# A change to a kernel

A Trainium2 kernel in Tile for eight cores. Each change is traced through the code before it is run; then its result is given, and at the end why.

## The inputs

From the reference program:

~~~python
kernel_name = 'mk_macaron_d1_jaxref_r8_e4ce5d'
~~~

The reference program's inputs, by name, type and shape, before any split over the cores:

~~~text
L0_attn_x: bfloat16 [2, 512, 256]
L0_attn_ln1_g: bfloat16 [256]
L0_attn_ln1_b: bfloat16 [256]
L0_attn_ln2_g: bfloat16 [256]
L0_attn_ln2_b: bfloat16 [256]
L0_attn_tm_decay: bfloat16 [256]
L0_attn_tm_first: bfloat16 [256]
L0_attn_tm_mk: bfloat16 [1, 1, 256]
L0_attn_tm_mv: bfloat16 [1, 1, 256]
L0_attn_tm_mr: bfloat16 [1, 1, 256]
L0_attn_Wk: bfloat16 [256, 256]
L0_attn_Wv: bfloat16 [256, 256]
L0_attn_Wr: bfloat16 [256, 256]
L0_attn_Wo: bfloat16 [256, 256]
L0_attn_cm_mk: bfloat16 [1, 1, 256]
L0_attn_cm_mr: bfloat16 [1, 1, 256]
L0_attn_Wkey: bfloat16 [1024, 256]
L0_attn_Wval: bfloat16 [256, 1024]
L0_attn_Wcr: bfloat16 [256, 256]
L0_ffn_router_w: bfloat16 [8, 256]
L0_ffn_shared_gate: bfloat16 [176, 256]
L0_ffn_shared_up: bfloat16 [176, 256]
L0_ffn_shared_down: bfloat16 [256, 176]
L0_ffn_w_gate: bfloat16 [8, 176, 256]
L0_ffn_w_up: bfloat16 [8, 176, 256]
L0_ffn_w_down: bfloat16 [8, 256, 176]
~~~

## The kernel

This version passes the check below.

~~~python
import concourse.bass as bass
from concourse import mybir
from concourse.libnrt import PhysicalAddress, get_dma_mask_from_physical, logical_to_physical_core_id
BF = mybir.dt.bfloat16
F32 = mybir.dt.float32
ALU = mybir.AluOpType
ACT = mybir.ActivationFunctionType
EPS = 1e-5
NT = 130
T1 = 129
LN_SET = "abs_reciprocal_sqrt_and_small"
EXP_SET = "exp_and_others"
def input_shard_spec():
    one = (("core_a", "core_b", "hbm"), None, None)
    return {"L0_ffn_w_down": one, "L0_ffn_w_up": one}
def kernel(tc, ins, outs):
    nc = tc.nc
    out = outs[0]
    with (
        tc.sbuf_pool(name="sb", bufs=1) as sb,
        tc.tile_pool(name="pT", bufs=3, space=bass.MemoryType.PSUM) as ppT,
        tc.tile_pool(name="pG", bufs=2, space=bass.MemoryType.PSUM) as ppG,
        tc.tile_pool(name="pU", bufs=2, space=bass.MemoryType.PSUM) as ppU,
        tc.tile_pool(name="pA", bufs=1, space=bass.MemoryType.PSUM) as ppA,
    ):
        _emit(tc, nc, ins, out, sb, ppT, ppG, ppU, ppA)
def _emit(tc, nc, ins, out, sb, ppT, ppG, ppU, ppA):
    every = [sb.tile(s, BF, name=f"every{i}")[:] for i, s in enumerate(([128, 4, 256], [64, 4, 256], [64, 4, 256]))]
    with tc.manual_schedule():
        _compute(tc, nc, ins, out, every, sb, ppT, ppG, ppU, ppA)
def _compute(tc, nc, ins, out, every, sb, ppT, ppG, ppU, ppA):
    V, S, P, PE, SP = nc.vector, nc.scalar, nc.gpsimd, nc.tensor, nc.sync
    x_rows = ins["L0_attn_x"].rearrange("b t h -> (b t) h")
    def T(shape, name, dt=F32):
        return sb.tile(shape, dt, name=name)
    idf = T([128, 128], "idf")
    idb = T([128, 128], "idb", BF)
    wg_n = T([128, 11, 256], "wg_n", BF)
    wu_n = T([88, 2, 256], "wu_n", BF)
    wuT = T([128, 8, 16, 11, 2], "wuT", BF)
    wd_n = T([128, 2, 176], "wd_n", BF)
    wdT = T([128, 11, 256], "wdT", BF)
    sg_n = T([88, 2, 256], "sg_n", BF)
    su_n = T([88, 2, 256], "su_n", BF)
    sd_n = T([128, 2, 176], "sd_n", BF)
    xn = T([128, 2, 256], "xn", BF)
    hm = T([128, 1], "hm")
    rw_n = T([8, 256], "rw_n", BF)
    wg_dr = ins["L0_ffn_w_gate"].rearrange("e i h -> (e i) h").rearrange("(p n) h -> p n h", n=11)
    pid = SP.partition_id()
    S.preload_act_table_set(LN_SET)
    V.memset(xn[:, 1, :], 0.0)
    P.memset(idf[:], 1.0)
    P.affine_select(out=idf[:], in_=idf[:], pattern=[[-1, 128]], compare_op=ALU.is_equal, fill=0.0, base=0, channel_multiplier=1)
    gather = tc.collective(replica_groups=[list(range(8))], shared_outs=[wuT[:], wdT[:], *every], sems=5)
    cc = gather.__enter__()
    P.dma_start(out=rw_n[:], in_=ins["L0_ffn_router_w"][:])
    P.dma_start(out=wg_n[:, 7:11], in_=wg_dr[:, 7:11])
    S.dma_start(out=wu_n[:], in_=ins["L0_ffn_w_up"].rearrange("o (k p) h -> p (o k) h", k=2))
    S.dma_start(out=wd_n[:], in_=ins["L0_ffn_w_down"].rearrange("e (p c) i -> p (e c) i", c=2))
    S.dma_start(out=wg_n[:, 0:3], in_=wg_dr[:, 0:3])
    SP.dma_start(out=xn[:, 0, :], in_=x_rows[bass.ds(pid * 128, 128), :])
    SP.dma_start(out=xn[0:2, 1, :], in_=x_rows[bass.ds((pid * 128 + 1022) % 1024, 2), :])
    SP.dma_start(out=wg_n[:, 3:7], in_=wg_dr[:, 3:7])
    PN = ["ln1_g", "ln1_b", "ln2_g", "ln2_b", "tm_mk", "tm_mv", "tm_mr", "cm_mk", "cm_mr"]
    NP = len(PN)
    pr = T([NP, 256], "pr", BF)
    for i, k in enumerate(PN):
        a = ins["L0_attn_" + k]
        SP.dma_start(out=pr[i : i + 1, :], in_=a.rearrange("a b h -> (a b) h") if len(a.shape) == 3 else a[:].unsqueeze(0))
    tfr = T([1, 256], "tfr", BF)
    SP.dma_start(out=tfr[:], in_=ins["L0_attn_tm_first"][:].unsqueeze(0))
    sq_n, sqT = {}, {}
    for k in ("Wk", "Wr", "Wv", "Wo", "Wcr"):
        sq_n[k] = T([128, 2, 256], "n_" + k, BF)
        sqT[k] = T([128, 2, 128, 2], k + "T", BF)
    key_n = T([128, 8, 256], "key_n", BF)
    val_n = T([128, 2, 1024], "val_n", BF)
    for k in ("Wk", "Wr", "Wv", "Wo"):
        SP.dma_start(out=sq_n[k][:], in_=ins["L0_attn_" + k].rearrange("(p c) h -> p c h", c=2))
    SP.dma_start(out=key_n[:], in_=ins["L0_attn_Wkey"].rearrange("(p n) h -> p n h", n=8))
    SP.dma_start(out=sq_n["Wcr"][:], in_=ins["L0_attn_Wcr"].rearrange("(p c) h -> p c h", c=2))
    SP.dma_start(out=val_n[:], in_=ins["L0_attn_Wval"].rearrange("(p c) i -> p c i", c=2))
    wz = T([128, 256], "wz", BF)
    V.memset(wz[:], 0.0)
    epsc = T([128, 2], "epsc")
    V.memset(epsc[:, 0:1], EPS)
    V.memset(epsc[:, 1:2], EPS * EPS)
    ones = T([128, 128], "ones", BF)
    V.memset(ones[:], 1.0 / 256)
    one_r = T([1, T1], "one_r", BF)
    V.memset(one_r[:], 1.0)
    V.tensor_copy(out=idb[:], in_=idf[:])
    hmt = T([128, 8], "hmt")
    V.memset(hmt[:], 1.0)
    V.memset(hmt[:, 0::4], 0.0)
    vpid = V.partition_id()
    V.tensor_copy(out=hm[:], in_=hmt[:, bass.ds(vpid, 1)])
    def keep_warm(k, pool=ppT, tag="T"):
        w = pool.tile([128, 256], F32, name="warm", tag=tag)
        for i in range(k):
            PE.matmul(w[:], lhsT=wz[:, 0:128], rhs=wz[:], start=True, stop=True)
    def evac(eng, dst, src, scale=None):
        if eng is V:
            if scale is None:
                V.tensor_copy(out=dst, in_=src)
            else:
                V.tensor_scalar(out=dst, in0=src, scalar1=scale, scalar2=None, op0=ALU.mult)
        else:
            S.activation(out=dst, in_=src, func=ACT.Copy, scale=1.0 if scale is None else scale)
    wgT = T([128, 11, 128, 2], "wgT", BF)
    wuo = T([128, 176, 2], "wuo", BF)
    sT = T([128, 4, 88, 2], "sT", BF)
    sdT = T([88, 2, 2, 128], "sdT", BF)
    wdo = T([128, 2, 2, 88], "wdo", BF)
    wds = T([88, 2, 256], "wds", BF)
    keyT = T([128, 8, 128, 2], "keyT", BF)
    valT = T([128, 4, 2, 128, 2], "valT", BF)
    def words(ap):
        return ap.bitcast(F32)
    def t_w(nats, dst, eng, rows=128, pool=ppT, tag="T"):
        ps = pool.tile([128, 4, 128], F32, name="psW", tag=tag)
        for i, nat in enumerate(nats):
            PE.transpose(out=ps[:, i, 0:rows], in_=nat, identity=idf[0:rows, 0:rows])
        return lambda: evac(eng, dst, ps[:, 0 : len(nats), 0:rows])
    def flat(a):
        return words(a.rearrange("p n q c -> p n (q c)"))
    def t_gu(nat, dst, n0, n1, eng):
        return t_w([words(nat[:, n, :]) for n in range(n0, n1)], flat(dst[:, n0:n1]), eng)
    def t_sh(eng):
        return t_w([words(nat[:, n, :]) for nat in (sg_n, su_n) for n in range(2)], flat(sT[:]), eng, 88)
    def t_down():
        for c in range(2):
            V.tensor_copy(out=wdo[:, c].rearrange("p k (j n) -> p k j n", n=11), in_=wd_n[:, c].rearrange("p (j k n) -> p k j n", k=2, n=11))
        ps = ppG.tile([88, 2, 256], BF, name="psD", tag="G")
        for k in range(2):
            for c in range(2):
                PE.transpose(out=ps[:, k, c * 128 : (c + 1) * 128], in_=wdo[:, c, k, :], identity=idb[:])
        return lambda: evac(S, wds[:], ps[:], scale=0.25)
    def t_up():
        ps = ppA.tile([128, 2, 88], F32, name="psU", tag="a0")
        for k in range(2):
            PE.transpose(out=ps[:, k, :], in_=words(wu_n[:, k, :]), identity=idf[0:88, 0:88])
        S.activation(out=words(wuo[:].rearrange("p i c -> p (i c)")), in_=ps[:].rearrange("p k i -> p (k i)"), func=ACT.Copy)
    def send_up():
        inc = cc.remote_dma_broadcast_einops(wuT[:].rearrange("p e j n c -> p e (j n c)"), wuo[:].rearrange("p i c -> p (i c)"), remote_sem=cc.sems[1], repeat="R p f -> S p R f")
        cc.wait_inc(cc.sems[1], inc, acquire=[wuT[:]])
    def send_down():
        inc = 0
        for k in range(2):
            inc += cc.remote_dma_broadcast_einops(wdT[k::2], wds[:, k, :], remote_sem=cc.sems[0], repeat="R (j n) f -> S (R j) n f", sizes={"n": 11})
        cc.wait_inc(cc.sems[0], inc, acquire=[wdT[:]])
    def t_sd(eng):
        ps = ppT.tile([128, 8, 128], BF, name="psT", tag="T")
        for n in range(2):
            for c in range(2):
                PE.transpose(out=ps[0:88, n * 2 + c, :], in_=sd_n[:, c, n::2], identity=idb[:])
        return lambda: evac(eng, sdT[:].rearrange("p n c q -> p (n c) q"), ps[0:88, 0:4, :], scale=0.25)
    def down_w(n):
        return wdT[:, n, :] if n < 11 else sdT[:, n - 11].rearrange("p c q -> p (c q)")
    def t_sq(k, eng):
        return t_w([words(sq_n[k][:, n, :]) for n in range(2)], flat(sqT[k][:]), eng)
    def t_key(h, eng):
        return t_w([words(key_n[:, n, :]) for n in range(h * 4, h * 4 + 4)], flat(keyT[:, h * 4 : h * 4 + 4]), eng)
    def t_val(h, eng):
        nats = [words(val_n[:, c, :])[:, m::4] for m in (2 * h, 2 * h + 1) for c in range(2)]
        return t_w(nats, flat(valT[:, 2 * h : 2 * h + 2].rearrange("p m c q e -> p (m c) q e")), eng)
    hid1 = T([128, 13, NT], "hid1", BF)
    hid2 = T([128, 13, 128], "hid2", BF)
    tnh = T([128, 13, NT], "tnh", BF)
    class Hidden:
        def __init__(self, n0, n1, z, t, hid):
            self.n0, self.n1, self.z, self.t, self.hid = n0, n1, z, t, hid
            self.p = 88 if n0 >= 11 else 128
        def w(self, up, n):
            if n >= 11:
                return sT[:, 2 * up + n - 11]
            if up:
                return wuT[:, :, :, n, :].rearrange("p e j c -> p (e j) c")
            return wgT[:, n]
        def mm(self, up):
            pool, tag = (ppU, "U") if up else (ppG, "G")
            ps = pool.tile([128, 512 // self.t, self.t], F32, name="up" if up else "gp", tag=tag)
            for n in range(self.n0, self.n1):
                for c in range(2):
                    PE.matmul(ps[0 : self.p, n - self.n0, :], lhsT=self.w(up, n)[:, :, c], rhs=self.z(c), start=(n == self.n0 and c == 0), stop=(n == self.n1 - 1 and c == 1), skip_group_check=True)
            return ps[0 : self.p, 0 : self.n1 - self.n0, :]
        def gate(self):
            self.g = self.mm(0)
        def up(self):
            self.u = self.mm(1)
        def tanh(self):
            self.th = tnh[0 : self.p, self.n0 : self.n1, 0 : self.t]
            S.activation(out=self.th, in_=self.g, func=ACT.Tanh, scale=0.5)
        def glu(self):
            self.hd = self.hid[0 : self.p, self.n0 : self.n1, :]
            V.scalar_tensor_tensor(out=self.hd, in0=self.th, scalar=1.0, in1=self.u, op0=ALU.add, op1=ALU.mult)
        def comb(self, cc, eng):
            eng.tensor_tensor(out=self.hd, in0=self.hd, in1=cc.unsqueeze(1).to_broadcast([128, self.n1 - self.n0, self.t]), op=ALU.mult)
    st = T([128, 2, 6], "st")
    mv = T([128, 2, 2], "mv")
    r0 = T([128, 2], "r0")
    m256 = T([128, 2], "m256")
    zt = T([128, 2, 256], "zt", BF)
    id2 = T([128, 128], "id2", BF)
    rwb = T([128, 8, 2], "rwb", BF)
    xT = T([128, NT, 2], "xT", BF)
    zb1 = T([128, NT, 2], "zb1", BF)
    GR = ((0, 128, slice(2, NT)), (1, 2, slice(0, 2)))
    def t_x(nat, name):
        ps = ppA.tile([128, NT], F32, name=name, tag="a0")
        for g, k, cols in GR:
            PE.transpose(out=ps[:, cols], in_=words(nat[0:k, g, :]), identity=idf[0:k, 0:k])
        return ps[:]
    def rsqrt(r, var):
        S.activation(out=r, in_=var, func=ACT.Abs_reciprocal_sqrt, bias=epsc[:, 0:1])
    keep_warm(11)
    t_up()
    send_up()
    P.dma_start(out=sg_n[:], in_=ins["L0_ffn_shared_gate"].rearrange("(p n) h -> p n h", n=2))
    P.dma_start(out=su_n[:], in_=ins["L0_ffn_shared_up"].rearrange("(p n) h -> p n h", n=2))
    e_d = t_down()
    P.dma_start(out=sd_n[:], in_=ins["L0_ffn_shared_down"].rearrange("(p c) i -> p c i", c=2))
    keep_warm(3)
    xps = t_x(xn, "xps")
    for g in (0, 1):
        V.bn_stats(out=st[:, g, :], in_=xn[:, g, :])
    for g in (0, 1):
        V.bn_aggr(out=mv[:, g, :], in_=st[:, g, :])
    rsqrt(r0[:], mv[:, :, 1])
    e_g0 = t_gu(wg_n, wgT, 0, 3, S)
    V.tensor_copy(out=words(xT[:].rearrange("p t c -> p (t c)")), in_=xps)
    V.tensor_scalar(out=m256[:], in0=mv[:, :, 0], scalar1=-256.0, scalar2=None, op0=ALU.mult)
    e_g0()
    e_d()
    S.preload_act_table_set(EXP_SET)
    rps = ppU.tile([128, 8], F32, name="rps", tag="U")
    PE.transpose(out=rps[:], in_=words(rw_n[:]), identity=idf[0:8, 0:8])
    e_g1 = t_gu(wg_n, wgT, 3, 7, V)
    keep_warm(1)
    for g in (0, 1):
        V.tensor_scalar(out=zt[:, g, :], in0=xn[:, g, :], scalar1=mv[:, g, 0:1], scalar2=r0[:, g : g + 1], op0=ALU.subtract, op1=ALU.mult)
    V.tensor_copy(out=words(rwb[:].rearrange("p e c -> p (e c)")), in_=rps[:])
    P.tensor_scalar(out=id2[:], in0=idb[:], scalar1=2.0, scalar2=None, op0=ALU.mult)
    send_down()
    zps = t_x(zt, "zps")
    e_g2 = t_gu(wg_n, wgT, 7, 11, S)
    V.tensor_copy(out=words(zb1[:].rearrange("p t c -> p (t c)")), in_=zps)
    e_g1()
    def bcast8(a, p, gs):
        return a.to_broadcast([p, gs, 8])
    H = [Hidden(n0, n1, lambda c: zb1[:, :, c], NT, hid1) for n0, n1 in ((0, 3), (3, 6), (6, 9), (9, 11), (11, 13))]
    lc = T([128, 2, 8], "lc")
    mx = T([128, 2, 8], "mx")
    ls = T([128, 2, 8], "ls")
    sl = T([128, 2, 8], "sl")
    ex = T([128, 2, 8], "ex")
    sm = T([128, 2], "sm")
    H[0].gate()
    H[0].tanh()
    e_g2()
    lg1 = ppU.tile([128, 3, 8], F32, name="lg1", tag="U")
    for c in range(2):
        PE.matmul(lg1[:, 2, :], lhsT=ones[:], rhs=rwb[:, :, c], start=(c == 0), stop=False, skip_group_check=True)
    for g in range(2):
        for c in range(2):
            PE.matmul(lg1[:, g, :], lhsT=xT[:, 2 - 2 * g : NT - 2 * g, c], rhs=rwb[:, :, c], start=False, stop=(g == 1 and c == 1), skip_group_check=True)
    for g in range(2):
        V.tensor_scalar(out=lc[:, g, :], in0=lg1[:, 2, :], scalar1=m256[:, g : g + 1], scalar2=None, op0=ALU.mult)
    V.tensor_tensor(out=lc[:], in0=lc[:], in1=lg1[:, 0:2, :], op=ALU.add)
    H[1].gate()
    H[1].tanh()
    for g in range(2):
        V.max(out=mx[:, g, :], in_=lc[:, g, :])
    H[0].up()
    V.tensor_tensor(out=ls[:], in0=lc[:], in1=bcast8(mx[:, :, 0:1], 128, 2), op=ALU.subtract)
    V.tensor_tensor(out=sl[:], in0=lc[:], in1=bcast8(mx[:, :, 1:2], 128, 2), op=ALU.is_ge)
    H[0].glu()
    H[1].up()
    for g in range(2):
        S.activation(out=ex[:, g, :], in_=ls[:, g, :], func=ACT.Exp, scale=r0[:, g : g + 1], accum_out=sm[:, g : g + 1])
    H[2].gate()
    H[2].tanh()
    H[1].glu()
    e_s = t_sh(S)
    e_s()
    V.reciprocal(out=sm[:], in_=sm[:])
    V.tensor_tensor(out=ex[:], in0=ex[:], in1=sl[:], op=ALU.mult)
    cb1 = T([128, 2, 8, 16], "cb1", BF)
    for g, k, cols in GR:
        V.tensor_scalar(out=cb1[0:k, g], in0=ex[0:k, g].unsqueeze(2).to_broadcast([k, 8, 16]), scalar1=sm[0:k, g : g + 1], scalar2=None, op0=ALU.mult)
    H[3].gate()
    H[3].tanh()
    H[2].up()
    hzT = T([128, 2, NT], "hzT")
    xzT = T([128, 2, NT], "xzT")
    P.tensor_scalar(out=hzT[:], in0=zb1[:].rearrange("p t c -> p c t"), scalar1=0.5, scalar2=None, op0=ALU.mult)
    P.tensor_tensor(out=xzT[:], in0=hzT[:], in1=xT[:].rearrange("p t c -> p c t"), op=ALU.add)
    d1 = [p.tile([128, NT], F32, name=f"d1{t}", tag=t)[:] for p, t in ((ppA, "a0"), (ppT, "T"))]
    c1p = ppT.tile([128, NT], F32, name="c1p", tag="T")
    for g, k, cols in GR:
        PE.matmul(c1p[:, cols], lhsT=cb1[0:k, g].rearrange("p e q -> p (e q)"), rhs=idb[0:k, 0:k], start=(g == 0), stop=(g == 1), skip_group_check=True)
    H[2].glu()
    c1 = T([128, NT], "c1", BF)
    V.tensor_copy(out=c1[:], in_=c1p[:])
    H[4].gate()
    H[4].tanh()
    H[0].comb(c1[:], P)
    H[3].up()
    e_sd = t_sd(S)
    e_sd()
    H[1].comb(c1[:], V)
    H[3].glu()
    H[4].up()
    H[2].comb(c1[:], V)
    H[3].comb(c1[:], V)
    H[4].glu()
    pps = ppT.tile([128, 16], F32, name="pps", tag="T")
    PE.transpose(out=pps[:, 0:NP], in_=words(pr[:]), identity=idf[0:NP, 0:NP])
    S.preload_act_table_set(LN_SET)
    pf = T([128, 2, NP], "pf")
    nb = T([128, 2, 2], "nb")
    hm1 = T([128, 1], "hm1")
    V.tensor_copy(out=pf[:], in_=pps[:, 0:NP].bitcast(BF).rearrange("p (n c) -> p c n", c=2))
    def spread(j, t, name):
        w = T([128, 2, t], name, BF)
        P.tensor_copy(out=w[:], in_=pf[:, :, j : j + 1].to_broadcast([128, 2, t]))
        return w
    P.tensor_scalar(out=hm1[:], in0=hm[:, 0:1], scalar1=-1.0, scalar2=None, op0=ALU.add)
    for i in range(2):
        P.tensor_scalar(out=nb[:, :, i], in0=pf[:, :, 1 + 2 * i], scalar1=hm1[:, 0:1], scalar2=None, op0=ALU.mult)
    b1t = spread(1, T1, "b1t")
    mkt = spread(4, T1, "mkt")
    mrt = spread(6, T1, "mrt")
    g1t = spread(0, NT, "g1t")
    P.tensor_scalar(out=g1t[:, :, 0:2], in0=g1t[:, :, 0:2], scalar1=hm[:, 0:1], scalar2=None, op0=ALU.mult)
    mvt = spread(5, T1, "mvt")
    def down1(ns, cs=(0, 1)):
        for n in ns:
            for c in cs:
                p = 88 if n >= 11 else 128
                PE.matmul(d1[c], lhsT=down_w(n)[:, c * 128 : (c + 1) * 128], rhs=hid1[0:p, n, :], start=n == 3, stop=n == 12)
    down1((3, 4, 5, 0, 1, 2))
    down1((6, 7, 8, 9, 10, 11, 12), (0,))
    down1((6, 7, 8, 9, 10, 11, 12), (1,))
    def bc2(r, t):
        return r.unsqueeze(1).to_broadcast([128, 2, t])
    def mean_mm(sp, src):
        for c in range(2):
            PE.matmul(sp, lhsT=ones[:], rhs=src[:, c, :], start=(c == 0), stop=(c == 1))
    def scale_shift(dg, r, i, t, k, name):
        h = T([128, 2, t], name, BF)
        for j in range(k):
            V.scalar_tensor_tensor(out=h[:, :, j : j + 1], in0=dg[:, :, j : j + 1], scalar=r[:, j : j + 1], in1=nb[:, :, i : i + 1], op0=ALU.mult, op1=ALU.add)
        V.tensor_tensor(out=h[:, :, k:t], in0=dg[:, :, k:t], in1=bc2(r[:, k:t], t - k), op=ALU.mult)
        dh = T([128, 2, t - 1], name + "d", BF)
        V.tensor_tensor(out=dh[:], in0=h[:, :, 1:t], in1=h[:, :, 0 : t - 1], op=ALU.subtract)
        return h, dh
    def mix(dh, m, t, name, eng=V):
        u = T([128, 2, t], name, BF)
        eng.tensor_tensor(out=u[:], in0=dh[:, :, 0:t], in1=m[:, :, 0:t], op=ALU.mult)
        return u
    def proj(ps, wT, n0, nb_, src, t, start=False, stop=False, hs=(0, 1)):
        for hc in hs:
            for j in range(nb_):
                PE.matmul(ps[:, j, :], lhsT=wT[:, n0 + j, :, hc], rhs=src[:, hc, 0:t], start=(start and j == 0 and hc == 0), stop=(stop and j == nb_ - 1 and hc == 1), skip_group_check=True)
    d1b = T([128, 2, NT], "d1b", BF)
    sq1 = T([128, 2, NT], "sq1", BF)
    for c in range(2):
        V.tensor_tensor(out=d1b[:, c], in0=d1[c], in1=xzT[:, c], op=ALU.add)
        V.tensor_tensor(out=sq1[:, c], in0=d1b[:, c], in1=d1b[:, c], op=ALU.mult)
    e_k = t_sq("Wk", S)
    e_r = t_sq("Wr", V)
    spm = ppG.tile([128, NT], F32, name="spm", tag="G")
    spq = ppU.tile([128, NT], F32, name="spq", tag="U")
    mean_mm(spm[:], d1b)
    e_k()
    e_r()
    m2 = T([128, NT], "m2")
    S.activation(out=m2[:], in_=spm[:], func=ACT.Square)
    mean_mm(spq[:], sq1)
    e_v = t_sq("Wv", S)
    e_o = t_sq("Wo", S)
    va = T([128, NT], "va")
    V.tensor_tensor(out=va[:], in0=spq[:], in1=m2[:], op=ALU.subtract)
    rc = T([128, NT], "rc", BF)
    ry = T([128, NT], "ry")
    S.activation(out=rc[:], in_=va[:], func=ACT.Abs_reciprocal_sqrt, scale=1.0 + EPS, bias=epsc[:, 1:2])
    rsqrt(ry[:], va[:])
    S.preload_act_table_set(EXP_SET)
    e_v()
    dc1 = T([128, 2, NT], "dc1", BF)
    dg1 = T([128, 2, NT], "dg1", BF)
    V.tensor_tensor(out=dc1[:], in0=d1b[:], in1=bc2(spm[:], NT), op=ALU.subtract)
    V.tensor_tensor(out=dg1[:], in0=dc1[:], in1=g1t[:], op=ALU.mult)
    kp = ppG.tile([128, 2, T1], F32, name="kp", tag="G")
    rp = ppU.tile([128, 2, T1], F32, name="rp", tag="U")
    vp = ppG.tile([128, 2, T1], F32, name="vp", tag="G")
    for j in range(2):
        PE.matmul(kp[:, j, :], lhsT=tfr[0:1, j::2], rhs=one_r[:], start=(j == 0), stop=False, skip_group_check=True)
    proj(kp, sqT["Wk"], 0, 2, b1t, T1)
    proj(rp, sqT["Wr"], 0, 2, b1t, T1, start=True)
    h1, dh1 = scale_shift(dg1, rc, 0, NT, 2, "h1")
    proj(vp, sqT["Wv"], 0, 2, b1t, T1, start=True)
    proj(kp, sqT["Wk"], 0, 2, h1, T1)
    proj(rp, sqT["Wr"], 0, 2, h1, T1)
    proj(vp, sqT["Wv"], 0, 2, h1, T1)
    uk = mix(dh1, mkt, T1, "uk")
    uv = mix(dh1, mvt, T1, "uv", P)
    ur = mix(dh1, mrt, T1, "ur")
    proj(kp, sqT["Wk"], 0, 2, uk, T1, stop=True)
    proj(rp, sqT["Wr"], 0, 2, ur, T1, stop=True)
    proj(vp, sqT["Wv"], 0, 2, uv, T1, stop=True)
    nm = T([128, 2, T1], "nm")
    V.tensor_scalar(out=nm[:], in0=kp[:], scalar1=1e38, scalar2=0.0, op0=ALU.add, op1=ALU.min)
    e2 = T([128, 2, T1], "e2", BF)
    e2r = T([128, 2, T1], "e2r", BF)
    ev = T([128, 2, T1], "ev", BF)
    tr = T([128, 2, T1], "tr")
    S.activation(out=tr[:], in_=rp[:], func=ACT.Tanh, scale=0.5)
    S.activation(out=e2[:], in_=nm[:], func=ACT.Exp)
    S.activation(out=e2r[:], in_=nm[:], func=ACT.Exp, scale=-1.0)
    e_o()
    e_key0 = t_key(0, S)
    e_key0()
    S.preload_act_table_set(LN_SET)
    y = T([128, 2, T1], "y", BF)
    P.tensor_tensor(out=y[:], in0=dc1[:, :, 1:NT], in1=bc2(ry[:, 1:NT], T1), op=ALU.mult)
    b2t = spread(3, T1, "b2t")
    mxt = spread(7, 128, "mxt")
    g2t = spread(2, T1, "g2t")
    P.tensor_scalar(out=g2t[:, :, 0:1], in0=g2t[:, :, 0:1], scalar1=hm[:, 0:1], scalar2=None, op0=ALU.mult)
    mct = spread(8, 128, "mct")
    qv = T([128, 2, T1], "qv", BF)
    V.scalar_tensor_tensor(out=qv[:], in0=tr[:], scalar=1.0, in1=vp[:], op0=ALU.add, op1=ALU.mult)
    V.tensor_tensor(out=ev[:], in0=e2[:], in1=e2r[:], op=ALU.mult)
    s1 = T([128, 2, T1], "s1", BF)
    V.tensor_tensor(out=s1[:], in0=qv[:], in1=ev[:], op=ALU.mult)
    e_key1 = t_key(1, V)
    e_key1()
    d2 = ppU.tile([128, 2, T1], F32, name="d2", tag="U")
    for c in range(2):
        PE.matmul(d2[:, c, :], lhsT=id2[:], rhs=y[:, c, :], start=(c == 0), stop=False, skip_group_check=True)
    e_cr = t_sq("Wcr", V)
    for c in range(2):
        for ci in range(2):
            PE.matmul(d2[:, c, :], lhsT=sqT["Wo"][:, c, :, ci], rhs=s1[:, ci, :], start=False, stop=(c == 1 and ci == 1), skip_group_check=True)
    d2b = T([128, 2, T1], "d2b", BF)
    sq2 = T([128, 2, T1], "sq2", BF)
    V.tensor_scalar(out=d2b[:], in0=d2[:], scalar1=0.5, scalar2=None, op0=ALU.mult)
    V.tensor_tensor(out=sq2[:], in0=d2b[:], in1=d2b[:], op=ALU.mult)
    spm2 = ppG.tile([128, T1], F32, name="spm2", tag="G")
    spq2 = ppU.tile([128, T1], F32, name="spq2", tag="U")
    e_val0 = t_val(0, V)
    KG = ((0, 2), (2, 5), (5, 8))
    kkp = [p.tile([128, 4, 128], F32, name="kkp", tag=t) for p, t in ((ppG, "G"), (ppT, "T"), (ppG, "G"))]
    proj(kkp[0], keyT, 0, KG[0][1], b2t, 128, start=True, hs=(0,))
    mean_mm(spm2[:], d2b)
    proj(kkp[0], keyT, 0, KG[0][1], b2t, 128, hs=(1,))
    m22 = T([128, T1], "m22")
    S.activation(out=m22[:], in_=spm2[:], func=ACT.Square)
    mean_mm(spq2[:], sq2)
    e_cr()
    va2 = T([128, T1], "va2")
    r2 = T([128, T1], "r2", BF)
    V.tensor_tensor(out=va2[:], in0=spq2[:], in1=m22[:], op=ALU.subtract)
    rsqrt(r2[:], va2[:])
    S.preload_act_table_set(EXP_SET)
    dc2 = T([128, 2, T1], "dc2", BF)
    dg2 = T([128, 2, T1], "dg2", BF)
    V.tensor_tensor(out=dc2[:], in0=d2b[:], in1=bc2(spm2[:], T1), op=ALU.subtract)
    V.tensor_tensor(out=dg2[:], in0=dc2[:], in1=g2t[:], op=ALU.mult)
    rs = ppA.tile([128, 256], F32, name="rs", tag="a0")
    for c in range(2):
        for i, (b, o) in enumerate(((d1b, 2), (d2b, 1))):
            PE.matmul(rs[:, c * 128 : (c + 1) * 128], lhsT=b[:, c, o : o + 128], rhs=idb[:], start=(c == 0 and i == 0), stop=(c == 1 and i == 1), skip_group_check=True)
    crp = ppU.tile([128, 256], F32, name="crp", tag="U")
    def proj_cr(src, start=False, stop=False):
        for hc in range(2):
            PE.matmul(crp[:], lhsT=src[:, hc, 0:128], rhs=sqT["Wcr"][:, :, :, hc].rearrange("p n q -> p (n q)"), start=(start and hc == 0), stop=(stop and hc == 1))
    proj(kkp[1], keyT, 2, 3, b2t, 128, start=True)
    proj_cr(b2t, start=True)
    e_val1 = t_val(1, S)
    proj(kkp[2], keyT, 5, 3, b2t, 128, start=True)
    h2, dh2 = scale_shift(dg2, r2, 1, T1, 1, "h2")
    ukk = mix(dh2, mxt, 128, "ukk")
    xkk = T([128, 2, 128], "xkk", BF)
    V.tensor_tensor(out=xkk[:], in0=h2[:, :, 0:128], in1=ukk[:], op=ALU.add)
    ucr = mix(dh2, mct, 128, "ucr", P)
    e_val0()
    e_val1()
    kk = T([128, 8, 128], "kk", BF)
    tk = T([128, 8, 128], "tk", BF)
    proj(kkp[0], keyT, 0, 2, h2, 128)
    proj_cr(h2)
    proj(kkp[0], keyT, 0, 2, ukk, 128, stop=True)
    proj(kkp[1], keyT, 2, 3, xkk, 128, stop=True)
    proj(kkp[2], keyT, 5, 3, xkk, 128, stop=True)
    proj_cr(ucr, stop=True)
    for (n0, n1), ps in zip(KG, kkp):
        S.activation(out=tk[:, n0:n1], in_=ps[:, 0 : n1 - n0], func=ACT.Tanh, scale=0.5)
    tcr = T([128, 256], "tcr")
    S.activation(out=tcr[:], in_=crp[:], func=ACT.Tanh, scale=0.5)
    S.preload_act_table_set(LN_SET)
    kvp = [p.tile([128, 128], F32, name="kvp" + t, tag=t)[:] for p, t in ((ppU, "U"), (ppT, "T"))]
    def val(c, ns):
        for n in ns:
            PE.matmul(kvp[c], lhsT=kk[:, n, :], rhs=valT[:, n // 2, c, :, n % 2], start=(n == 0), stop=(n == 7))
    for (n0, n1), ps in zip(KG, kkp):
        V.scalar_tensor_tensor(out=kk[:, n0:n1], in0=tk[:, n0:n1], scalar=1.0, in1=ps[:, 0 : n1 - n0], op0=ALU.add, op1=ALU.mult)
    for ns in ((0, 1), (2, 3, 4), (5, 6, 7)):
        for c in range(2):
            val(c, ns)
    skv = T([128, 256], "skv")
    x3 = T([128, 256], "x3")
    st3 = T([128, 2, 6], "st3")
    mv3 = T([128, 2], "mv3")
    hs = [slice(0, 128), slice(128, 256)]
    for i, q in enumerate(hs):
        V.scalar_tensor_tensor(out=skv[:, q], in0=tcr[:, q], scalar=1.0, in1=kvp[i], op0=ALU.add, op1=ALU.mult)
    for q in hs:
        V.scalar_tensor_tensor(out=x3[:, q], in0=skv[:, q], scalar=0.25, in1=rs[:, q], op0=ALU.mult, op1=ALU.add)
    for i, q in enumerate(hs):
        V.bn_stats(out=st3[:, i, :], in_=x3[:, q])
    keep_warm(16)
    V.bn_aggr(out=mv3[:], in_=st3[:].rearrange("p a b -> p (a b)"))
    r3 = T([128, 1], "r3")
    rsqrt(r3[:], mv3[:, 1:2])
    S.preload_act_table_set(EXP_SET)
    xc = T([128, 256], "xc", BF)
    V.tensor_scalar(out=xc[:], in0=x3[:], scalar1=mv3[:, 0:1], scalar2=None, op0=ALU.subtract)
    dr = T([128, 128], "dr", BF)
    V.tensor_scalar(out=dr[:], in0=idb[:], scalar1=r3[:, 0:1], scalar2=None, op0=ALU.mult)
    zp3 = ppT.tile([128, 2, 128], F32, name="zp3", tag="T")
    for c in range(2):
        PE.matmul(zp3[:, c, :], lhsT=xc[:, c * 128 : (c + 1) * 128], rhs=dr[:], start=(c == 0), stop=(c == 1), skip_group_check=True)
    z3T = T([128, 2, 128], "z3T", BF)
    V.tensor_copy(out=z3T[:], in_=zp3[:])
    hz = T([128, 256], "hz")
    xz = T([128, 256], "xz")
    P.tensor_scalar(out=hz[:], in0=xc[:], scalar1=r3[:, 0:1], scalar2=0.5, op0=ALU.mult, op1=ALU.mult)
    P.tensor_tensor(out=xz[:], in0=hz[:], in1=x3[:], op=ALU.add)
    H = [Hidden(n0, n1, lambda c: z3T[:, c, :], 128, hid2) for n0, n1 in ((0, 4), (4, 8), (8, 11), (11, 13))]
    op = [p.tile([128, 128], F32, name="op" + t, tag=t)[:] for p, t in ((ppA, "a0"), (ppT, "T"))]
    def down2(ns, cs=(0, 1)):
        for n in ns:
            p = 88 if n >= 11 else 128
            for c in cs:
                PE.matmul(op[c], lhsT=hid2[0:p, n, :], rhs=down_w(n)[:, c * 128 : (c + 1) * 128], start=(n == 4), stop=(n == 12))
    lg2 = ppT.tile([128, 8], F32, name="lg2", tag="T")
    for c in range(2):
        PE.matmul(lg2[:], lhsT=z3T[:, c, :], rhs=rwb[:, :, c], start=(c == 0), stop=(c == 1))
    H[0].gate()
    H[0].up()
    mx2 = T([128, 8], "mx2")
    nb2 = T([128, 1], "nb2")
    sl2 = T([128, 8], "sl2")
    ex2 = T([128, 8], "ex2")
    sm2 = T([128, 1], "sm2")
    V.max(out=mx2[:], in_=lg2[:])
    V.tensor_scalar(out=nb2[:], in0=mx2[:, 0:1], scalar1=-1.0, scalar2=None, op0=ALU.mult)
    V.tensor_scalar(out=sl2[:], in0=lg2[:], scalar1=mx2[:, 1:2], scalar2=None, op0=ALU.is_ge)
    S.activation(out=ex2[:], in_=lg2[:], func=ACT.Exp, bias=nb2[:, 0:1], accum_out=sm2[:, 0:1])
    H[0].tanh()
    V.reciprocal(out=sm2[:], in_=sm2[:])
    V.scalar_tensor_tensor(out=ex2[:], in0=ex2[:], scalar=sm2[:, 0:1], in1=sl2[:], op0=ALU.mult, op1=ALU.mult)
    cb2 = T([128, 8, 16], "cb2", BF)
    V.tensor_copy(out=cb2[:], in_=ex2[:].unsqueeze(2).to_broadcast([128, 8, 16]))
    H[1].gate()
    H[0].glu()
    c2p = ppT.tile([128, 128], F32, name="c2p", tag="T")
    c2 = T([128, 128], "c2", BF)
    H[1].tanh()
    H[1].up()
    PE.matmul(c2p[:], lhsT=cb2[:].rearrange("p e q -> p (e q)"), rhs=idb[:], start=True, stop=True)
    S.copy(out=c2[:], in_=c2p[:])
    H[2].gate()
    H[1].glu()
    H[2].tanh()
    H[0].comb(c2[:], P)
    H[2].up()
    H[3].gate()
    H[3].tanh()
    H[1].comb(c2[:], V)
    H[2].glu()
    H[3].up()
    H[2].comb(c2[:], V)
    H[3].glu()
    down2((4, 5, 6, 7))
    down2((0, 1, 2, 3))
    down2((8, 9, 10))
    for c in range(2):
        down2((11, 12), (c,))
    mine = T([128, 256], "mine", BF)
    for c in range(2):
        V.tensor_tensor(out=mine[:, c::2], in0=op[c], in1=xz[:, c * 128 : (c + 1) * 128], op=ALU.add)
    for arm in tc.SwitchCoreId([mybir.EngineType.Pool, mybir.EngineType.SP, mybir.EngineType.Activation]):
        rank = arm.logical % 8
        node = arm.node_id_4
        chip = [logical_to_physical_core_id(arm.logical - rank + r, node, trn_type="TRN2") for r in range(8)]
        masks = [get_dma_mask_from_physical(core, chip[0]) for core in chip]
        to = PhysicalAddress.from_phys(chip[0], node_id=node)
        near = rank < 4
        for k in (0,) if near else (1, 2):
            rows = mine[:] if near else mine[64 * (k - 1) : 64 * k]
            cc.remote_dma(every[k][:, rank % 4, :], rows, remote_sem=cc.sems[2 + k], pid=to.pnc, routing_id=to.rid, dma_engine_mask=masks[rank])
        if rank == 0:
            for k, senders in enumerate((masks[0:4], masks[4:8], masks[4:8])):
                cc.wait_inc(cc.sems[2 + k], sum(bin(m).count("1") for m in senders), acquire=[every[k]])
            rows = out.rearrange("b t h -> (b t) h").rearrange("(r p) h -> p r h", p=128)
            SP.dma_start(out=rows[:, 0:4], in_=every[0])
            S.dma_start(out=rows[0:64, 4:8], in_=every[1])
            SP.dma_start(out=rows[64:128, 4:8], in_=every[2])
    gather.__exit__(None, None, None)
~~~

## The check

Each version is built for the chip and then run in the instruction-level simulator with its race detector on. The run must end, and the outputs must be finite and agree with the reference within bounds. A version can fail by a data race, a semaphore race, a deadlock, NaN or inf, wrong values, a read of memory that it has not written, or a refusal by the build. The simulator fills memory that was never written with NaN and refuses most reads of bytes that still belong to an earlier tile. Tile gives a tile its slot at its first write; tiles of one tag take their slots in the order in which the code first writes them, while other ready work may be reordered; a deadlock over slots is found when the kernel is built. The race detector takes semaphore waits and drains, with what follows from them, as order. Queue order serves between TensorE's matmuls and transposes, except in the row-tile case below; on another engine it does not order a compute instruction's write after an earlier compute instruction's read, whatever the distance. It also counts as data races, when nothing orders them, two engines on one PSUM bank and 32-partition quadrant, reads included; two matmuls from different row tiles of one tiling mode into one bank and quadrant; and two Pool instructions in which different Q7 cores both read or both write the same 16 partitions, the cores being counted from each operand's start partition. A wait on an engine's compute instruction covers its earlier compute instructions. Most reads of SBUF or PSUM bytes last written under another tensor's name are refused, padding included.

## Change 1, to the kernel above

~~~diff
--- before.py
+++ after.py
@@ -136,7 +136,7 @@
         for k in range(2):
             for c in range(2):
                 PE.transpose(out=ps[:, k, c * 128 : (c + 1) * 128], in_=wdo[:, c, k, :], identity=idb[:])
-        return lambda: evac(S, wds[:], ps[:], scale=0.25)
+        return lambda: evac(V, wds[:], ps[:], scale=0.25)
     def t_up():
         ps = ppA.tile([128, 2, 88], F32, name="psU", tag="a0")
         for k in range(2):
@@ -232,21 +232,22 @@
     V.tensor_copy(out=words(xT[:].rearrange("p t c -> p (t c)")), in_=xps)
     V.tensor_scalar(out=m256[:], in0=mv[:, :, 0], scalar1=-256.0, scalar2=None, op0=ALU.mult)
     e_g0()
-    e_d()
     S.preload_act_table_set(EXP_SET)
     rps = ppU.tile([128, 8], F32, name="rps", tag="U")
     PE.transpose(out=rps[:], in_=words(rw_n[:]), identity=idf[0:8, 0:8])
-    e_g1 = t_gu(wg_n, wgT, 3, 7, V)
-    keep_warm(1)
+    e_g1 = t_gu(wg_n, wgT, 3, 5, V)
     for g in (0, 1):
         V.tensor_scalar(out=zt[:, g, :], in0=xn[:, g, :], scalar1=mv[:, g, 0:1], scalar2=r0[:, g : g + 1], op0=ALU.subtract, op1=ALU.mult)
     V.tensor_copy(out=words(rwb[:].rearrange("p e c -> p (e c)")), in_=rps[:])
     P.tensor_scalar(out=id2[:], in0=idb[:], scalar1=2.0, scalar2=None, op0=ALU.mult)
     send_down()
     zps = t_x(zt, "zps")
+    e_g3 = t_gu(wg_n, wgT, 5, 7, V)
+    e_d()
     e_g2 = t_gu(wg_n, wgT, 7, 11, S)
     V.tensor_copy(out=words(zb1[:].rearrange("p t c -> p (t c)")), in_=zps)
     e_g1()
+    e_g3()
     def bcast8(a, p, gs):
         return a.to_broadcast([p, gs, 8])
     H = [Hidden(n0, n1, lambda c: zb1[:, :, c], NT, hid1) for n0, n1 in ((0, 3), (3, 6), (6, 9), (9, 11), (11, 13))]
@@ -386,9 +387,9 @@
     rc = T([128, NT], "rc", BF)
     ry = T([128, NT], "ry")
     S.activation(out=rc[:], in_=va[:], func=ACT.Abs_reciprocal_sqrt, scale=1.0 + EPS, bias=epsc[:, 1:2])
+    e_v()
     rsqrt(ry[:], va[:])
     S.preload_act_table_set(EXP_SET)
-    e_v()
     dc1 = T([128, 2, NT], "dc1", BF)
     dg1 = T([128, 2, NT], "dg1", BF)
     V.tensor_tensor(out=dc1[:], in0=d1b[:], in1=bc2(spm[:], NT), op=ALU.subtract)
~~~

### Trace

1. The diff, in order.
 - `t_down`: the evacuation of `psD` (pool `ppG`, tag "G", [88, 2, 256] bf16) into `wds` moves from S to V.
 - After `e_g0()`: `e_d()` is removed. `e_g1` shrinks from chunks 3..7 to 3..5 (tag "T"), and `keep_warm(1)` (tag "T") is removed.
 - After `zps = t_x(zt, "zps")`: `e_g3` (chunks 5..7, tag "T", V) and `e_d()` are added. `e_g3()` follows `e_g1()`.
 - In the first layer norm, `e_v()` (S, `psW` into `sqT["Wv"]`) moves ahead of `rsqrt(ry[:], va[:])` and the EXP preload.

2. Is the engine change in `t_down` legal? `evac` takes the V branch: `V.tensor_scalar(out=dst, in0=src, scalar1=scale, scalar2=None, op0=ALU.mult)`, with in0 the bf16 `psD` in PSUM and out the bf16 `wds` in SBUF. The Trainium skill's PSUM page lets VectorE read any dtype at element alignment and limits only writes to 4-byte dtypes. One tensor input is in PSUM, on 88 partitions starting at 0, and `wds` is [88, 2, 256], so the shapes agree. The operand is legal.

3. Are chunks 3..7 of `wgT` still covered? `e_g1` writes `dst[:, 3:5]` from two transposes, evacuated as `ps[:, 0:2, 0:128]`. `e_g3` writes `dst[:, 5:7]` likewise. `e_g2` writes 7..11 and `e_g0` writes 0..3, so all 11 chunks are written. `H[1].gate()` reads 3..5 and 5, after `e_g3()` in code order.

4. Can the "T" slots (3) lock? First writes in order: warm(11), warm(3), g0, g1, g3, g2. These take slots 0, 1, 2, 0, 1, 2. The warm tiles have no readers, and g0 is evacuated by `e_g0()` before g2 needs slot 2. g1 and g3 are evacuated on V behind the `zb1` copy, which needs only `zps`; g2 goes on S after `H[0].tanh()`. The next "T" tile is `e_s`'s, which needs slot 0, freed by `e_g1()`. Nothing is circular.

5. Can tag "G" (2 slots) lock? `psD` takes slot 0, and `H[0].gate()` takes slot 1. `e_d()` stands before `H[0].gate()`, so `psD` is released by the time `H[1].gate()` wants slot 0. Single-slot tag "a0": psU, xps, zps, each evacuated before the next one's first write; `zps` is read by the `zb1` copy. No cycle appears.

6. Who writes `wds` before its first read? The tile is declared by `wds = T([88, 2, 256], "wds", BF)`, and its only writer is the lambda returned by `t_down`, run by `e_d()`. No memset or DMA touches it. Its reader is `send_down`: `cc.remote_dma_broadcast_einops(wdT[k::2], wds[:, k, :], ...)`. Earlier `e_d()` preceded `send_down()`. Now the code reads `send_down()`, `zps = ...`, `e_g3 = ...`, `e_d()`.

7. Could dependency tracking repair that order? Tile records accesses as the code traces them, so the broadcast meets a `wds` that has no writer and gets no read-after-write edge. The later V write gets a write-after-read edge behind the broadcast, which fixes the wrong order instead of hiding it. For k = 0 the send reads `wds[:, 0, :]` and for k = 1 `wds[:, 1, :]`: all 88 × 512 elements are unwritten, on all eight cores. `mine` is far downstream, so the read is met first.

8. Downstream, `wdT` would receive the NaN fill; `down_w(n)` for n < 11 feeds it to `d1`. The semaphore counts are untouched: `inc` is still summed over two sends and `cc.wait_inc(cc.sems[0], inc, acquire=[wdT[:]])` would be met, so no hang comes from there.

9. Does the moved `e_v()` matter? It is an S Copy under the LN set; the skill's ScalarE page says copy sits in every set. Its `psW` was written by `t_sq("Wv", S)` earlier, and `sqT["Wv"]` is read only by later `proj(vp, ...)`. It merely precedes `rsqrt(ry)`. Closed.

10. Weighing: the slots, operands and `wgT` coverage hold. The broadcast of `wds` ahead of its only writer is certain on every schedule. It should surface as a read of memory never written, before any NaN reaches an output.

Verdict before the run: it reads memory that it has not written, or goes out of bounds (chance of passing: 3 in 100).

### Result

The version read memory that it had not written, or went out of bounds.

~~~text
concourse.bass_interp.WorkerFailure: Worker process crashed during simulation: 2 (exit code 1), 4 (exit code 1), 5 (exit code 1)
Worker 2 raised RuntimeError: Attempt to read data for sbuf tensor wds_196 (id: 46) accessed memory that's uninitialized
(The other workers' errors are in this exception's `raised`, and on stderr.)
~~~

## Trying a fix

Steps 6 and 7 of the trace found this fault: worker 2's message names `wds_196`, the tile that `send_down()` reads before `e_d()` writes it. A repair has to supply that write ahead of the broadcast; placed directly before `send_down()`, it stays late and on V.

~~~diff
--- before.py
+++ after.py
@@ -241,8 +241,8 @@
     V.tensor_copy(out=words(rwb[:].rearrange("p e c -> p (e c)")), in_=rps[:])
     P.tensor_scalar(out=id2[:], in0=idb[:], scalar1=2.0, scalar2=None, op0=ALU.mult)
+    e_d()
     send_down()
     zps = t_x(zt, "zps")
     e_g3 = t_gu(wg_n, wgT, 5, 7, V)
-    e_d()
     e_g2 = t_gu(wg_n, wgT, 7, 11, S)
     V.tensor_copy(out=words(zb1[:].rearrange("p t c -> p (t c)")), in_=zps)
~~~

With `e_d()` traced before `send_down()`, both sends gain a wait on the V write that fills all 88 x 512 elements of `wds`. On V the evacuation stands behind the `rwb` copy and needs only the earlier transposes into `psD`, so no cycle over tag "G" arises. The six first "T" tiles keep their former count. The remaining risk is a hidden fault in the split of `e_g1` or the moved `e_v()`; both look sound. Chance of passing: 94 in 100.

The patched version passed the check.

The pass confirms that writing `wds` before the sends removes the fault; the patched version was not run on a chip. The patch cures it and adds only the needed order. It gives up the change's place for `e_d()` behind the `zps` and `e_g3` transposes, while the sequence of V instructions stays as in the change. Moving `send_down()` below `e_d()` is another place to mend. No hunk was tested alone.

## Why change 1 failed

The deciding rule comes from the code and the message: a tile must be written before the line that sends it, and creating the lambda at `e_d = t_down()` emits the copies and transposes, not the write. Before the change, `e_d()` right after `e_g0()` protected the sender.

A chip would be harmed as well: whatever bytes lay in the tile would be sent as down weights. No chip run was made.

The trace in hindsight. The forecast was right. Step 6 decided it, by listing the sole writer and the new order of the two calls; step 7 showed why dependency tracking cannot repair that order.

The label "In the first layer norm" in step 1 is loose rather than wrong. The `rc`/`ry` normalization is the one scaled by `ln1_g`, through `g1t`, but it follows `down1`, and in code order `rsqrt(r0[:], mv[:, :, 1])` comes before it. The finding does not rest on the label.

The patched version keeps the V evacuation, the split into `e_g1` and `e_g3` and the moved `e_v()`. Its pass supports steps 2, 3, 4, 5 and 9 together in the simulator and proves none of them alone. The NaN spread in step 8 was not run to an output.

To carry over. When an evacuation is deferred through a returned lambda and its call is moved, check that every consumer of its destination, remote sends included, still comes after the call in code order, not merely after the line that created the lambda.
